# A change to a kernel

A Trainium2 kernel in Tile for eight cores. Each change is traced through the code before it is run; then its result is given, and at the end why.

## The inputs

From the reference program:

~~~python
kernel_name = 'mk_macaron_d1_jaxref_r4_876934'
~~~

The reference program's inputs, by name, type and shape, before any split over the cores:

~~~text
L0_attn_x: bfloat16 [2, 2048, 256]
L0_attn_W1_q: bfloat16 [512, 64]
L0_attn_W2_q: bfloat16 [512, 64]
L0_attn_W1_k: bfloat16 [256, 64]
L0_attn_W2_k: bfloat16 [256, 64]
L0_attn_W_v: bfloat16 [256, 256]
L0_attn_b_v: bfloat16 [256]
L0_attn_W_o: bfloat16 [256, 256]
L0_attn_b_o: bfloat16 [256]
L0_ffn_gate_w: bfloat16 [16, 256]
L0_ffn_gate_b: bfloat16 [16]
L0_ffn_We1: bfloat16 [16, 256, 128]
L0_ffn_be1: bfloat16 [16, 128]
L0_ffn_We2: bfloat16 [16, 128, 256]
L0_ffn_be2: bfloat16 [16, 256]
L0_ffn_We3: bfloat16 [16, 256, 128]
L0_ffn_be3: bfloat16 [16, 128]
L0_ffn_ws1: bfloat16 [256, 256]
L0_ffn_bs1: bfloat16 [256]
L0_ffn_ws2: bfloat16 [256, 256]
L0_ffn_bs2: bfloat16 [256]
L0_ffn_ws3: bfloat16 [256, 256]
L0_ffn_bs3: bfloat16 [256]
~~~

## The kernel

This version passes the check below.

~~~python
import numpy as np
import ml_dtypes
import concourse.bass as bass
import concourse.tile as tile
from concourse import mybir
BF = mybir.dt.bfloat16
F32 = mybir.dt.float32
AF = mybir.ActivationFunctionType
ALU = mybir.AluOpType
AX = mybir.AxisListType.X
ET = mybir.EngineType
PAIRS = [(0, 1), (0, 2), (0, 3), (1, 2), (1, 3), (2, 3)]
JSIGN = [1, -1, 1, 1, -1, 1]
GROUPS8 = [list(range(8))]
C0, C1 = 272, 256
def input_shard_spec():
    return {"L0_attn_x": ("core_a", None, None)}
def head_of(g, cq):
    jp, ip = g // 2, g % 2
    jj, ii = cq // 2, cq % 2
    return 4 * (2 * jp + jj) + 2 * ip + ii
def const_tables():
    bf = np.zeros((128, 128 * 3 + 1024 + 256), np.float32)
    bf[:, 0:128] = np.eye(128)
    row = np.arange(128)
    grp = np.where(row % 32 < 24, (row // 32) * 4 + (row % 32) // 6, -1 - row)
    bf[:, 128:256] = (grp[:, None] == grp[None, :]) * (grp[:, None] >= 0)
    bf[:, 256:384] = np.where(row[None, :] >= row[:, None], 3.0e38, 0.0)
    for wk, perm in ((0, False), (1, True)):
        sel = np.zeros((128, 4, 128), np.float32)
        for j in range(4):
            for i in range(4):
                for cc in range(6):
                    a, b = PAIRS[5 - cc if perm else cc]
                    roles = [(0, a), (1, b), (0, b), (1, a)]
                    if perm and JSIGN[cc] < 0:
                        roles = roles[2:] + roles[:2]
                    for ty, (s, f) in enumerate(roles):
                        sel[64 * s + 16 * j + 4 * i + f, ty, 32 * j + 6 * i + cc] = 1.0
        bf[:, 384 + 512 * wk:896 + 512 * wk] = sel.reshape(128, 512)
    for ip in range(2):
        for cq in range(4):
            for d in range(16):
                src = 16 * (4 * (cq // 2) + 2 * ip + cq % 2) + d
                bf[src, 1408 + 128 * ip + 32 * cq + d] = 1.0
    f = np.zeros((128, 144), np.float32)
    q = row % 32
    for i in range(4):
        f[:, i] = ((q >= 6 * i) & (q < 6 * i + 6)) * 6.0 ** -0.5
    f[:, 4:8] = 1.0
    f[:, 4] = 0.0
    f[:, 8] = q == 24
    f[:, 9] = 1e-5
    f[:, 10] = 0.5 * 17 * np.log(2.0)
    f[:, 11:15] = row[:, None] == 32 * np.arange(4)[None, :] + 16
    f[:, 16:144] = np.eye(128)
    return bf.astype(ml_dtypes.bfloat16), f
class K:
    def __init__(self, tc, ins, outs, ctx):
        self.tc, self.nc = tc, tc.nc
        self.ins = {k[3:]: v for k, v in ins.items()}
        self.out = outs[0]
        nc = tc.nc
        self.pid = nc.partition_id()
        self.r = nc.snap(self.pid % 4)
        self.b4 = (self.pid // 4) * 4
        P = lambda name, bufs, **kw: ctx.enter_context(tc.tile_pool(name=name, bufs=bufs, **kw))
        self.cst = P("cst", 1)
        self.wk = P("wk", 2)
        self.exq = P("exq", 4)
        self.ps = P("ps", 2, space=bass.MemoryType.PSUM)
    def psA(self):
        return self.ps.tile([128, 2, 512], F32, name="A", tag="A", bufs=2)
    def psO(self):
        return self.ps.tile([128, 512], F32, name="O", tag="O", bufs=1)
    def psM(self, dt=F32):
        return self.ps.tile([128, 512 if dt == F32 else 1024], dt, name="M", tag="M", bufs=3)
    def load(self):
        nc, I, c = self.nc, self.ins, self.cst
        x, r = I["attn_x"], self.r
        bfn, fn = const_tables()
        cb_d = nc.inline_tensor(bfn, name="cstb_dram")
        cf_d = nc.inline_tensor(fn, name="cstf_dram")
        self.xc = c.tile([128, 4, 256], BF, name="xc")
        self.xh = c.tile([128, 256], BF, name="xh")
        nc.vector.memset(self.xh[:], 0.0)
        x4 = x[0].rearrange("(T m r i) d -> T r m i d", m=4, r=4, i=32)
        ld = lambda eng, T: eng.dma_start(out=self.xc[:, T, :], in_=x4[T, bass.ds(r, 1)].rearrange("o m i d -> (o m) i d"))
        ld(nc.sync, 0)
        ld(nc.scalar, 1)
        nc.sync.dma_start(
            out=self.xh[1:16, :],
            in_=x[0, 127:127 + 15 * 128, :].rearrange("(m t) d -> m t d", t=128)[:, bass.ds(r * 32, 1), :].rearrange("m o d -> m (o d)"),
        )
        nc.scalar.dma_start(out=self.xh[0:1, :], in_=x[0][bass.ds((r * 32 + 127) % 128, 1), :])
        ld(nc.sync, 2)
        ld(nc.scalar, 3)
        self.tab(False)
        cb = c.tile([128, 1664], BF, name="cstb")
        cf = c.tile([128, 144], F32, name="cstf")
        nc.gpsimd.dma_start(out=cb[:, 0:384], in_=cb_d[:, 0:384])
        nc.gpsimd.dma_start(out=cf[:], in_=cf_d[:, :])
        self.gnat = c.tile([16, 256], BF, name="gnat")
        nc.scalar.dma_start(out=self.gnat[:], in_=I["ffn_gate_w"][:, :])
        self.gb = c.tile([128, 16], BF, name="gb")
        nc.scalar.dma_start(out=self.gb[:], in_=I["ffn_gate_b"].rearrange("(o e) -> o e", o=1).broadcast_to([128, 16]))
        self.ident, self.G, self.tri = cb[:, 0:128], cb[:, 128:256], cb[:, 256:384]
        self.selq, self.selk = cb[:, 384:896], cb[:, 896:1408]
        self.selo = [cb[:, 1408:1536], cb[:, 1536:1664]]
        self.im, self.hm4, self.e24 = cf[:, 0:4], cf[:, 4:8], cf[:, 8:9]
        self.eps, self.lnsc, self.dsel, self.identf = cf[:, 9:10], cf[:, 10:11], cf[:, 11:15], cf[:, 16:144]
        self.bst = c.tile([36, 128], BF, name="bst")
        nc.sync.dma_start(out=self.bst[0:16, :], in_=I["ffn_be1"][:, :])
        nc.sync.dma_start(out=self.bst[16:32, :], in_=I["ffn_be3"][:, :])
        nc.gpsimd.dma_start(out=self.bst[32:34, :], in_=I["ffn_bs1"].rearrange("(s i) -> s i", s=2))
        nc.gpsimd.dma_start(out=self.bst[34:36, :], in_=I["ffn_bs3"].rearrange("(s i) -> s i", s=2))
        nc.gpsimd.dma_start(out=cb[:, 384:1664], in_=cb_d[:, 384:1664])
        self.wnat = c.tile([128, 3, 2, 128], BF, name="wnat")
        for s, nm in ((0, "W1"), (1, "W2")):
            nc.gpsimd.dma_start(out=self.wnat[:, 2, :, 64 * s:64 * s + 64], in_=I[f"attn_{nm}_k"].rearrange("(p k) e -> p k e", k=2))
            for h in range(2):
                nc.gpsimd.dma_start(out=self.wnat[:, h, :, 64 * s:64 * s + 64],
                                    in_=I[f"attn_{nm}_q"][256 * h:256 * h + 256].rearrange("(p k) e -> p k e", k=2))
        self.wo = c.tile([128, 2, 256], BF, name="wo")
        nc.gpsimd.dma_start(out=self.wo[:], in_=I["attn_W_o"].rearrange("(k p) e -> p k e", k=2))
        self.ws1 = c.tile([128, 2, 256], BF, name="ws1")
        self.ws3 = c.tile([128, 2, 256], BF, name="ws3")
        self.ws2 = c.tile([128, 2, 256], BF, name="ws2")
        nc.sync.dma_start(out=self.ws1[:], in_=I["ffn_ws1"].rearrange("(p k) i -> p k i", k=2))
        nc.sync.dma_start(out=self.ws3[:], in_=I["ffn_ws3"].rearrange("(p k) i -> p k i", k=2))
        self.w1, self.w3, self.w2 = [], [], []
        for q in range(4):
            for nm, lst in (("1", self.w1), ("3", self.w3)):
                t = c.tile([128, 4, 2, 128], BF, name=f"w{nm}_{q}")
                nc.sync.dma_start(out=t[:], in_=I["ffn_We" + nm][4 * q:4 * q + 4].rearrange("e (p k) i -> p e k i", k=2))
                lst.append(t)
            if q == 0:
                nc.sync.dma_start(out=self.ws2[:], in_=I["ffn_ws2"].rearrange("(s p) d -> p s d", s=2))
            t = c.tile([128, 4, 256], BF, name=f"w2_{q}")
            nc.sync.dma_start(out=t[:], in_=I["ffn_We2"][4 * q:4 * q + 4].rearrange("e i d -> i e d"))
            self.w2.append(t)
        self.be2a = c.tile([128, 256], BF, name="be2a")
        nc.vector.memset(self.be2a[:], 0.0)
        nc.sync.dma_start(out=self.be2a[0:16, :], in_=I["ffn_be2"][:, :])
        nc.sync.dma_start(out=self.be2a[16:17, :], in_=I["ffn_bs2"].rearrange("(o d) -> o d", o=1))
        self.wv = c.tile([128, 2, 256], BF, name="wv")
        nc.sync.dma_start(out=self.wv[:], in_=I["attn_W_v"].rearrange("(p k) e -> p k e", k=2))
        self.bv = c.tile([128, 2, 1], BF, name="bv")
        nc.sync.dma_start(out=self.bv[:], in_=I["attn_b_v"].rearrange("(k p o) -> p k o", k=2, o=1))
        self.bo = c.tile([128, 2], BF, name="bo")
        nc.sync.dma_start(out=self.bo[:], in_=I["attn_b_o"].rearrange("(p k) -> p k", k=2))
        self.cbt = [c.tile([128, 5, 128], BF, name=f"cbt{w}") for w in range(2)]
        self.warm = c.tile([128, 512], BF, name="warm")
        nc.vector.memset(self.warm[:], 0.0)
        self.ones = c.tile([128, 128], BF, name="ones")
        nc.vector.memset(self.ones[:], 1.0 / 256.0)
        nc.vector.memset(self.cbt[0][:], 0.0)
        nc.vector.memset(self.cbt[0][:, :, 16:17], 1.0)
        for i in range(16):
            wp = self.psA()
            nc.tensor.matmul(wp[:, 0, 0:512], lhsT=self.ones[:], rhs=self.warm[:], start=True, stop=True)
        self.va = []
        for ch in range(2):
            va = c.tile([128, 8, 16, 32], BF, name=f"va{ch}")
            nc.gpsimd.memset(va[:], 0.0)
            nc.gpsimd.memset(va[:, :, :, 16:17], 1.0)
            self.va.append(va)
        nc.gpsimd.memset(self.cbt[1][:], 0.0)
        nc.gpsimd.memset(self.cbt[1][:, :, 16:17], 1.0)
    def prep_ffn(self):
        nc, c = self.nc, self.cst
        self.gT = c.tile([128, 2, 16], BF, name="gT")
        pt = self.psM(BF)
        for k in range(2):
            nc.tensor.transpose(pt[:, 16 * k:16 * k + 16], self.gnat[:, k::2], self.ident[0:16, 0:16])
        nc.vector.tensor_copy(self.gT[:].rearrange("p k e -> p (k e)"), pt[:, 0:32])
        pt = self.psM(BF)
        nc.tensor.transpose(pt[:, 0:36], self.bst[:, :], self.ident[0:36, 0:36])
        self.bias = c.tile([128, 36], F32, name="bias")
        nc.vector.tensor_copy(self.bias[:], pt[:, 0:36])
        self.mask = c.tile([128, 32], BF, name="mask")
        nc.vector.tensor_copy(self.mask[:], self.tri[:, bass.ds(self.r * 32, 32)])
        self.hm = c.tile([128, 1], F32, name="hm")
        nc.vector.tensor_copy(self.hm[:], self.hm4[:, bass.ds(self.r, 1)])
    def prep_attn(self):
        nc, c = self.nc, self.cst
        self.W = []
        for w in range(3):
            Wt = c.tile([128, 2, 4, 128], BF, name=f"Wext{w}")
            pt = self.psM(BF)
            for k in range(2):
                nc.tensor.transpose(pt[:, 128 * k:128 * k + 128], self.wnat[:, w, k, :], self.ident)
            nt = self.wk.tile([128, 256], BF, name="natT", tag="natT")
            nc.scalar.copy(nt[:], pt[:, 0:256])
            for k in range(2):
                pm = self.psM()
                nc.tensor.matmul(pm[:], lhsT=nt[:, 128 * k:128 * k + 128], rhs=self.selk if w == 2 else self.selq, start=True, stop=True)
                nc.scalar.copy(Wt[:, k].rearrange("p a b -> p (a b)"), pm[:])
            self.W.append(Wt)
        self.wop = c.tile([128, 4, 256], BF, name="wop")
        for g in range(4):
            pm = self.psM()
            nc.tensor.matmul(pm[:, 0:256], lhsT=self.selo[g % 2], rhs=self.wo[:, g // 2, :], start=True, stop=True)
            nc.scalar.copy(self.wop[:, g, :], pm[:, 0:256])
        pt = self.psM()
        for kc in range(2):
            for hc in range(2):
                nc.tensor.matmul(pt[:, kc:kc + 1], lhsT=self.wo[:, hc, kc::2], rhs=self.bv[:, hc, :],
                                 start=(hc == 0), stop=(hc == 1))
        self.bot = c.tile([128, 2], F32, name="bot")
        nc.vector.tensor_tensor(self.bot[:], pt[:, 0:2], self.bo[:], ALU.add)
    def tab(self, silu):
        self.nc.scalar.preload_act_table_set("silu_and_others" if silu else "natural_log_exp_and_others")
    def ln1(self):
        nc, wk, c = self.nc, self.wk, self.cst
        st = c.tile([128, 5, 6], F32, name="l1st")
        mv = c.tile([128, 5, 2], F32, name="l1mv")
        rs = c.tile([128, 5], F32, name="l1rs")
        nb = c.tile([128, 5], F32, name="l1nb")
        src = [self.xh[:]] + [self.xc[:, t, :] for t in range(4)]
        for t in range(5):
            nc.vector.bn_stats(st[:, t, :], src[t])
            nc.vector.bn_aggr(mv[:, t, :], st[:, t, :])
        nc.scalar.activation(rs[:], mv[:, :, 1], AF.Ln, bias=self.eps)
        nc.scalar.activation(rs[:], rs[:], AF.Exp, scale=-0.5)
        nc.vector.scalar_tensor_tensor(nb[:], mv[:, :, 0], -1.0, rs[:], ALU.mult, ALU.mult)
        self.xT = c.tile([128, 2, 528], BF, name="xT")
        self.xn1 = c.tile([128, 2, 528], BF, name="xn1")
        xt = c.tile([128, 5, 256], BF, name="l1x")
        for t in range(5):
            nc.vector.tensor_scalar(xt[:, t, :], src[t], rs[:, t:t + 1], nb[:, t:t + 1], ALU.mult, ALU.add)
        for dst, get in ((self.xn1, lambda t: xt[:, t, :]), (self.xT, lambda t: src[t])):
            for t in range(5):
                w = 16 if t == 0 else 128
                o = 0 if t == 0 else 128 * t - 112
                pt = self.psM(BF)
                for k in range(2):
                    nc.tensor.transpose(pt[:, w * k:w * k + w], get(t)[0:w, k::2], self.ident[0:w, 0:w])
                eng = nc.vector.tensor_copy if dst is self.xn1 else nc.scalar.copy
                eng(dst[:, :, o:o + w], pt[:, 0:2 * w].rearrange("p (k t) -> p k t", k=2))
    def ln_T(self, xb, xsrc, n, name, bg=False):
        nc = self.nc
        mean = self.psM()
        for k in range(2):
            nc.tensor.matmul(mean[:, 0:n], lhsT=self.ones[:], rhs=xb[:, k, :], start=(k == 0), stop=(k == 1))
        d = self.wk.tile([128, 2 * 272], F32, name="ln_d", tag="ln_d", bufs=1)[:, 0:2 * n].rearrange("p (k t) -> p k t", k=2)
        nc.vector.tensor_tensor(d, xsrc, mean[:, 0:n].unsqueeze(1).broadcast_to([128, 2, n]), ALU.subtract)
        sq = self.wk.tile([128, 2 * 272], BF, name="ln_sq", tag="ln_sq", bufs=1)[:, 0:2 * n].rearrange("p (k t) -> p k t", k=2)
        if bg:
            nc.vector.tensor_tensor(sq, d, d, ALU.mult)
        else:
            yield
            nc.scalar.activation(sq, d, AF.Square)
        var = self.psM()
        for k in range(2):
            nc.tensor.matmul(var[:, 0:n], lhsT=self.ones[:], rhs=sq[:, k, :], start=(k == 0), stop=(k == 1))
        for _ in range(3 if bg else 1):
            yield
        rs = self.wk.tile([128, 272], F32, name="ln_rs", tag="ln_rs", bufs=1)[:, 0:n]
        nc.scalar.activation(rs, var[:, 0:n], AF.Ln, bias=self.eps)
        nc.scalar.activation(rs, rs, AF.Exp, scale=-0.5)
        xn = self.cst.tile([128, 2, n], BF, name=name)
        nc.vector.tensor_tensor(xn[:], d, rs.unsqueeze(1).broadcast_to([128, 2, n]), ALU.mult)
        self.xn = xn
    def gate(self, xn, n, cbt, nm, bg=False):
        nc, wk = self.nc, self.wk
        starts = list(range(n % 128, n, 128))
        if n % 128:
            starts = [0] + starts
        NT = len(starts)
        lg = self.psM()
        for ti, s in enumerate(starts):
            for k in range(2):
                nc.tensor.matmul(lg[:, 16 * ti:16 * ti + 16], lhsT=xn(k)[:, s:s + 128], rhs=self.gT[:, k, :],
                                 start=(ti == 0 and k == 0), stop=(k == 1), skip_group_check=True)
        T = lambda nm_, *sh: wk.tile([128, NT, *sh], F32, name=nm_, tag=f"{nm_}{NT}", bufs=1)
        V = nc.vector
        b16 = lambda ap: ap.unsqueeze(2).broadcast_to([128, NT, 16])
        lg3 = lg[:, 0:16 * NT].rearrange("p (t e) -> p t e", e=16)
        mx = T("g_mx")
        V.reduce_max(mx[:], lg3, axis=AX)
        ex = T("g_ex", 16)
        V.tensor_tensor(ex[:], lg3, b16(mx[:]), ALU.subtract)
        if bg:
            yield
            yield
        nc.scalar.activation(ex[:], ex[:], AF.Exp)
        sm = T("g_sm")
        V.reduce_sum(sm[:], ex[:], axis=AX)
        V.reciprocal(sm[:], sm[:])
        pr = T("g_pr", 16)
        V.tensor_tensor(pr[:], ex[:], b16(sm[:]), ALU.mult)
        sc = T("g_sc", 16)
        V.tensor_tensor(sc[:], pr[:], self.gb[:].unsqueeze(1).broadcast_to([128, NT, 16]), ALU.add)
        s2 = sc[:].rearrange("p t (g h f) -> p (t g) h f", h=2, f=2)
        m2 = T("g_m2", 4, 2)[:].rearrange("p t g h -> p (t g) h")
        a2 = T("g_a2", 4, 2)[:].rearrange("p t g h -> p (t g) h")
        V.tensor_tensor(m2, s2[:, :, :, 0], s2[:, :, :, 1], ALU.max)
        V.tensor_tensor(a2, s2[:, :, :, 0], s2[:, :, :, 1], ALU.add)
        t1 = T("g_t1", 4)[:].rearrange("p t g -> p (t g)")
        gs = T("g_gs", 4)[:].rearrange("p t g -> p (t g)")
        V.tensor_tensor(t1, m2[:, :, 0], m2[:, :, 1], ALU.add)
        V.tensor_tensor(gs, a2[:, :, 0], a2[:, :, 1], ALU.max)
        V.tensor_tensor(gs, gs, t1, ALU.max)
        g2 = gs.rearrange("p (t h f) -> p t h f", h=2, f=2)
        M = T("g_M", 2)
        mm = T("g_mm", 2)
        V.tensor_tensor(M[:], g2[:, :, :, 0], g2[:, :, :, 1], ALU.max)
        V.tensor_tensor(mm[:], g2[:, :, :, 0], g2[:, :, :, 1], ALU.min)
        th = T("g_th")
        th2 = T("g_th2")
        V.tensor_tensor(th[:], M[:, :, 0], M[:, :, 1], ALU.min)
        V.tensor_tensor(th2[:], mm[:, :, 0], mm[:, :, 1], ALU.max)
        V.tensor_tensor(th[:], th[:], th2[:], ALU.max)
        kp = T("g_kp", 4)
        V.tensor_tensor(kp[:], gs.rearrange("p (t g) -> p t g", g=4), th[:].unsqueeze(2).broadcast_to([128, NT, 4]), ALU.is_ge)
        V.tensor_scalar(kp[:], kp[:], -1.0, 1e30, ALU.add, ALU.mult)
        sc4 = sc[:].rearrange("p t (g f) -> p (t g) f", f=4)
        V.tensor_tensor(sc4, sc4, kp[:].rearrange("p t g -> p (t g)").unsqueeze(2).broadcast_to([128, NT * 4, 4]), ALU.add)
        t8 = T("g_t8", 8)
        for ti in range(NT):
            V.max(t8[:, ti, :], sc[:, ti, :])
        V.tensor_tensor(sc[:], sc[:], t8[:, :, 1:2].broadcast_to([128, NT, 16]), ALU.is_ge)
        V.tensor_tensor(cbt[:, 0:NT, 0:16], sc[:], pr[:], ALU.mult)
        cT = self.cst.tile([128, n], BF, name=f"cT{nm}")
        pt = self.psM(BF)
        for ti, s in enumerate(starts):
            nc.tensor.transpose(pt[:, 128 * ti:128 * ti + 128], cbt[:, ti, :], self.ident)
        h = n % 128
        if h:
            V.tensor_copy(cT[:, 0:h], pt[:, 0:h])
        V.tensor_copy(cT[:, h:n], pt[:, 128 * NT - (n - h):128 * NT])
        cdr = nc.dram_tensor(f"cdr{nm}", [16, n], BF)
        nc.sync.dma_start(out=cdr[:, :], in_=cT[0:16, :])
        parts = [(C0, 528)] if n == 528 else [(0, n)]
        self.cB = [None] if n == 528 else []
        for a, b in parts:
            cB = self.cst.tile([128, 16 * 272], BF, name=f"cB{nm}_{a}", tag="cB0" if nm == "g2" or (nm == "g1" and a == 0) else "cB1")
            cB = cB[:, 0:16 * (b - a)].rearrange("p (e t) -> p e t", e=16)
            nc.sync.dma_start(out=cB, in_=cdr[:, a:b].unsqueeze(0).broadcast_to([128, 16, b - a]))
            self.cB.append(cB)
        self.cT = cT
    def experts(self, e):
        if e < 16:
            q, f = e // 4, e % 4
            return (lambda k: self.w1[q][:, f, k, :], lambda k: self.w3[q][:, f, k, :], lambda k: self.w2[q][:, f, k::2],
                    self.bias[:, e:e + 1], self.bias[:, 16 + e:17 + e])
        s = e - 16
        return (lambda k: self.ws1[:, k, 128 * s:128 * s + 128], lambda k: self.ws3[:, k, 128 * s:128 * s + 128],
                lambda k: self.ws2[:, s, k::2], self.bias[:, 32 + s:33 + s], self.bias[:, 34 + s:35 + s])
    ORDER = [16, 17] + list(range(16))
    def y_tiles(self, n):
        if n <= 256:
            t = self.psM()
            return [t[:, 0:n], t[:, 256:256 + n]], True
        return [self.psO()[:, 0:n], self.psM()[:, 0:n]], False
    def w2_mm(self, y, shared, e, first, g):
        W2 = self.experts(e)[2]
        for k in range(2):
            self.nc.tensor.matmul(y[k], lhsT=W2(k), rhs=g, start=first and (k == 0 or not shared), stop=False, skip_group_check=True)
    def w2_end(self, y, cT):
        for k in range(2):
            self.nc.tensor.matmul(y[k], lhsT=self.be2a[:, k::2], rhs=cT, start=False, stop=True, skip_group_check=True)
    def ffn_direct(self, xn, n, cT, cB):
        nc, wk = self.nc, self.wk
        y, shared = self.y_tiles(n)
        ws = []
        if cB is not None:
            WB = self.cst.tile([128, 18 * 256], BF, name="f_wb", tag="hb3")
        for e in self.ORDER:
            W1, W3, _, b1, b3 = self.experts(e)
            h = self.psA()
            for hi, W in ((0, W1), (1, W3)):
                for k in range(2):
                    nc.tensor.matmul(h[:, hi, 0:n], lhsT=W(k), rhs=xn(k), start=(k == 0), stop=(k == 1))
            s1 = wk.tile([128, 272], BF, name="f_s", tag="f_s", bufs=3)[:, 0:n]
            nc.scalar.activation(s1, h[:, 0, 0:n], AF.Silu, bias=b1)
            if cB is None:
                w = wk.tile([128, 272], BF, name="f_w", tag="f_w", bufs=4)[:, 0:n]
            else:
                w = WB[:, 256 * len(ws):256 * len(ws) + 256]
            nc.vector.scalar_tensor_tensor(w, h[:, 1, 0:n], b3, s1, ALU.add, ALU.mult)
            ws.append(w)
            if e < 16:
                g = wk.tile([128, 272], BF, name="f_g", tag="f_g", bufs=3)[:, 0:n]
                if cB is None:
                    cp = self.psM()
                    nc.tensor.matmul(cp[:, 0:n], lhsT=self.ident[:, e:e + 1].broadcast_to([128, 128]), rhs=cT, start=True, stop=True)
                    cs = wk.tile([128, 272], BF, name="f_c", tag="f_c", bufs=3)[:, 0:n]
                    nc.scalar.copy(cs, cp[:, 0:n])
                    nc.vector.tensor_tensor(g, w, cs, ALU.mult)
                else:
                    nc.vector.tensor_tensor(g, w, cB[:, e, :], ALU.mult)
            else:
                g = w
            self.w2_mm(y, shared, e, e == 16, g)
        self.w2_end(y, cT)
        return y
    def fb_h(self, xn, cB, wide):
        nc = self.nc
        n = 256
        H1 = self.cst.tile([128, 18 * 256], BF, name="fb_h1", tag="hb1")[:].rearrange("p (e t) -> p e t", e=18)
        H3 = self.cst.tile([128, 18 * 256], BF, name="fb_h3", tag="hb3")[:].rearrange("p (e t) -> p e t", e=18)
        self.H13 = H1, H3
        t = None
        for i, e in enumerate(self.ORDER):
            W1, W3, _, b1, b3 = self.experts(e)
            if wide:
                if i % 2 == 0:
                    t = self.psA()
                h = t[:, i % 2, :]
            else:
                h = self.psM()[:]
            for hi, W in ((0, W1), (1, W3)):
                for k in range(2):
                    nc.tensor.matmul(h[:, 256 * hi:256 * hi + n], lhsT=W(k), rhs=xn(k), start=(k == 0 and hi == 0),
                                     stop=(k == 1), skip_group_check=True)
            if wide:
                nc.scalar.activation(H1[:, i, :], h[:, 0:n], AF.Identity, bias=b1)
            else:
                nc.vector.tensor_scalar(H1[:, i, :], h[:, 0:n], b1, None, ALU.add)
            if e < 16:
                nc.vector.scalar_tensor_tensor(H3[:, i, :], h[:, 256:256 + n], b3, cB[:, e, :], ALU.add, ALU.mult)
            else:
                nc.vector.tensor_scalar(H3[:, i, :], h[:, 256:256 + n], b3, None, ALU.add)
            yield
    def fb_silu(self):
        nc = self.nc
        H1, H3 = self.H13
        self.tab(True)
        for a in range(0, 18, 9):
            nc.scalar.activation(H1[:, a:a + 9, :], H1[:, a:a + 9, :], AF.Silu)
        self.tab(False)
        for a in range(0, 18, 3):
            (nc.gpsimd if a % 2 else nc.vector).tensor_tensor(H3[:, a:a + 3, :], H1[:, a:a + 3, :], H3[:, a:a + 3, :], ALU.mult)
    def fb_w2(self, cT):
        H3 = self.H13[1]
        y, shared = self.y_tiles(256)
        for i, e in enumerate(self.ORDER):
            self.w2_mm(y, shared, e, e == 16, H3[:, i, :])
            if i % 3 == 2:
                yield
        self.w2_end(y, cT)
        self.y = y
    def resid(self, y, x, n, nm, bg=False):
        nc = self.nc
        x2 = self.cst.tile([128, 2, n], F32, name=nm)
        xb = self.wk.tile([128, 2 * 272], BF, name="r_b", tag="r_b")[:, 0:2 * n].rearrange("p (k t) -> p k t", k=2)
        for k in range(2):
            nc.vector.scalar_tensor_tensor(x2[:, k, :], y[k], 0.5, x[:, k, :], ALU.mult, ALU.add)
            if bg:
                nc.gpsimd.tensor_copy(xb[:, k, :], x2[:, k, :])
            else:
                nc.scalar.copy(xb[:, k, :], x2[:, k, :])
        return x2, xb
    def ext_norm(self, srcs, out, bg=False):
        nc, wk = self.nc, self.wk
        nt = len(srcs) * 2
        pr = []
        for hi in range(2):
            p = self.psM()
            for half in range(2):
                a = 0
                for (Wt, xs) in srcs:
                    for k in range(2):
                        nc.tensor.matmul(p[:, 256 * half:256 * half + 256], lhsT=Wt[:, k, 2 * hi + half, :], rhs=xs(k),
                                         start=(a == 0 and half == 0), stop=(a == nt - 1), skip_group_check=True)
                        a += 1
            a = wk.tile([128, 256], F32, name="e_a", tag="e_a", bufs=2)
            if not bg:
                yield
            (nc.vector.tensor_copy if bg else nc.scalar.copy)(a[:], p[:, 0:256])
            m = wk.tile([128, 256], F32, name="e_m", tag="e_m", bufs=2)
            nc.vector.tensor_tensor(m[:], a[:], p[:, 256:512], ALU.mult)
            pr.append(m)
        L = wk.tile([128, 256], F32, name="e_L", tag="e_L", bufs=1)
        nc.vector.tensor_tensor(L[:], pr[0][:], pr[1][:], ALU.subtract)
        sq = wk.tile([128, 256], BF, name="e_sq", tag="e_sq", bufs=2)
        if bg:
            nc.vector.tensor_tensor(sq[:], L[:], L[:], ALU.mult)
        else:
            yield
            nc.scalar.activation(sq[:], L[:], AF.Square)
        n2 = self.psM()
        nc.tensor.matmul(n2[:, 0:256], lhsT=self.G, rhs=sq[:], start=True, stop=True)
        rn = wk.tile([128, 256], F32, name="e_rn", tag="e_rn", bufs=1)
        nc.vector.tensor_scalar(rn[:], n2[:, 0:256], 1e-24, 2.0 ** 17, ALU.max, ALU.mult)
        for _ in range(5 if bg else 1):
            yield
        nc.scalar.activation(rn[:], rn[:], AF.Ln)
        nc.scalar.activation(rn[:], rn[:], AF.Exp, scale=-0.5, bias=self.lnsc)
        nc.vector.tensor_tensor(out, L[:], rn[:], ALU.mult)
    def qkv_send(self, c, xn, bg=False):
        nc, tc, wk = self.nc, self.tc, self.wk
        h = 16 if c == 0 else 0
        pay = self.cst.tile([128, 768], BF, name=f"pay{c}")
        xo = xn[:, :, h:h + 256]
        nc.gpsimd.tensor_copy(pay[:, 256:768].rearrange("p (k t) -> p k t", k=2), xo)
        xs = lambda k: xn[:, k, h:h + 256]
        yield from self.ext_norm([(self.W[2], xs)], pay[:, 0:256], bg)
        recv = self.cst.tile([128, 6144], BF, name=f"recv{c}", tag=f"r{c}")[:].rearrange("p (s f) -> p s f", s=8)
        with tc.collective(replica_groups=GROUPS8, shared_outs=[recv], sems=1) as cc:
            (s,) = cc.sems
            cc.remote_dma_broadcast_einops(recv, pay[:], remote_sem=s, repeat="R p f -> S p R f")
            cc.wait_inc(s, 16, acquire=[recv])
        self.recv = recv
    def q_ext(self, c, xn, bg=False):
        nc, wk = self.nc, self.wk
        h = 16 if c == 0 else 0
        xs = lambda k: xn[:, k, h:h + 256]
        if c == 0:
            self.halo = self.cst.tile([128, 2, 16], BF, name="halo")
            nc.vector.tensor_copy(self.halo[:], xn[:, :, 0:16])
            nc.vector.tensor_scalar(self.halo[:, :, 0:1], self.halo[:, :, 0:1], self.hm[:], None, ALU.mult)
        xp = wk.tile([128, 2, 8, 32], BF, name="xp", tag="xp", bufs=1)
        for k in range(2):
            nc.vector.tensor_copy(xp[:, k, :, 1:32], xs(k).rearrange("p (m i) -> p m i", i=32)[:, :, 0:31])
        nc.vector.tensor_copy(xp[:, :, :, 0], self.halo[:, :, 8 * c:8 * c + 8])
        lq = wk.tile([128, 256], F32, name="lq", tag="lq", bufs=1)
        yield from self.ext_norm([(self.W[0], xs), (self.W[1], lambda k: xp[:, k].rearrange("p m i -> p (m i)"))], lq[:], bg)
        qp = self.cst.tile([128, 4, 256], BF, name=f"qp{c}")
        for i in range(4):
            (nc.gpsimd if bg else nc.vector).tensor_scalar(qp[:, i, :], lq[:], self.im[:, i:i + 1], None, ALU.mult)
        self.qp[c] = qp
    def kv_recv(self, c, recv):
        nc = self.nc
        kT = self.cst.tile([128, 8, 4, 32], BF, name=f"kT{c}")
        xa = self.cst.tile([128, 2, 8, 4, 32], BF, name=f"xa{c}", tag="xa")
        src = recv[:, bass.ds(self.b4, 4), :]
        nc.vector.tensor_scalar(kT[:], src[:, :, 0:256].rearrange("p r (m i) -> p m r i", i=32), self.e24, None, ALU.add)
        for k in range(2):
            nc.vector.tensor_copy(xa[:, k], src[:, :, 256 + 256 * k:512 + 256 * k].rearrange("p r (m i) -> p m r i", i=32))
        va = self.va[c]
        for mp in range(4):
            pv = self.psM()
            for mi in range(2):
                for k in range(2):
                    nc.tensor.matmul(pv[:, 256 * mi:256 * mi + 256], lhsT=xa[:, k, 2 * mp + mi].rearrange("p r i -> p (r i)"), rhs=self.wv[:, k, :],
                                     start=(k == 0 and mi == 0), stop=(k == 1), skip_group_check=True)
            nc.vector.tensor_copy(va[:, 2 * mp:2 * mp + 2, :, 0:16], pv[:].rearrange("p (m h d) -> p m h d", m=2, d=16))
        return kT
    def attn(self, c):
        nc, wk = self.nc, self.wk
        qp = self.qp[c]
        at = self.cst.tile([128, 4, 256], BF, name=f"at{c}")
        self.at = at
        d = 8 * c
        packs = [[m] for m in range(d)] + [[d], [d + 1, d + 7], [d + 2, d + 6], [d + 3, d + 5], [d + 4]]
        steps = [(g, ms) for gp in range(2) for part in (packs[:d], packs[d:]) for g in (2 * gp, 2 * gp + 1) for ms in part]
        N = len(steps)
        Ss, Ps, Os = {}, {}, {}
        def widths(ms):
            o = 0
            for m in ms:
                q0 = max(0, 32 * (m - d))
                yield m, q0, 256 - q0, o
                o += 256 - q0
        def scores(i):
            g, ms = steps[i]
            jp, ip = g // 2, g % 2
            S = Ss[i] = self.psA()
            for m, q0, n, o in widths(ms):
                for jj in range(2):
                    j = 2 * jp + jj
                    nc.tensor.matmul(S[:, jj, 2 * o:2 * o + 2 * n].rearrange("p (a q) -> p a q", a=2),
                                     lhsT=self.kT[m // 8][32 * j:32 * j + 32, m % 8].rearrange("p r i -> p (r i)"),
                                     rhs=qp[32 * j:32 * j + 32, 2 * ip:2 * ip + 2, q0:256], start=True, stop=True)
        def expo(i):
            g, ms = steps[i]
            S = Ss.pop(i)
            w = 2 * sum(n for _, _, n, _ in widths(ms))
            P = Ps[i] = self.exq.tile([128, 2, 512], BF, name="P", tag="P")
            nc.scalar.activation(P[:, :, 0:w], S[:, :, 0:w], AF.Exp)
            for m, q0, n, o in widths(ms):
                if m >= d:
                    pv = P[:, :, 2 * o:2 * o + 2 * n].rearrange("p a (b q) -> p a b q", b=2)[:, :, :, 0:32]
                    nc.vector.tensor_tensor(pv, pv, self.mask[:].unsqueeze(1).unsqueeze(1).broadcast_to([128, 2, 2, 32]), ALU.min)
        def pv(i):
            g, ms = steps[i]
            P = Ps.pop(i)
            if ms is packs[0] and g % 2 == 0:
                Os[0] = self.psO()
            O = Os[0][:, 256 * (g % 2):256 * (g % 2) + 256]
            for m, q0, n, o in widths(ms):
                for cq in range(4):
                    nc.tensor.matmul(O[32 * cq:32 * cq + 32, q0:256], lhsT=self.va[m // 8][:, m % 8, head_of(g, cq), :],
                                     rhs=P[:, cq // 2, 2 * o + n * (cq % 2):2 * o + n * (cq % 2) + n],
                                     start=(m == 0 and g % 2 == 0), stop=(ms is packs[-1] and m == ms[-1]),
                                     tile_position=(0, 32 * cq), skip_group_check=True)
            if ms is packs[-1]:
                Ob = wk.tile([128, 256], F32, name="Ob", tag="Ob")
                nc.vector.tensor_copy(Ob[:], O)
                db = self.psM()
                for t in range(2):
                    nc.tensor.matmul(db[:, 256 + 4 * t:260 + 4 * t], lhsT=Ob[:, 128 * t:128 * t + 128], rhs=self.dsel,
                                     start=(t == 0), stop=True, skip_group_check=True)
                rd = wk.tile([128, 8], F32, name="rd", tag="rd")
                nc.vector.reciprocal(rd[:], db[:, 256:264])
                rb = wk.tile([128, 256], F32, name="rb", tag="rb", bufs=1)
                nc.vector.tensor_copy(rb[:].rearrange("p (t d) -> p t d", d=32), rd[:].unsqueeze(2).broadcast_to([128, 8, 32]))
                for t in range(2):
                    nc.tensor.matmul(db[:, 128 * t:128 * t + 128], lhsT=rb[:, 128 * t:128 * t + 128],
                                     rhs=self.identf, start=False, stop=True, skip_group_check=True)
                nc.vector.tensor_tensor(at[:, g, :], Ob[:], db[:, 0:256], ALU.mult)
        scores(0)
        scores(1)
        for i in range(N):
            expo(i)
            if i + 2 < N:
                scores(i + 2)
            if i >= 1:
                pv(i - 1)
            yield
        pv(N - 1)
    def out_proj(self, c, at, x2):
        nc = self.nc
        h = 16 if c == 0 else 0
        x3 = self.cst.tile([128, 2, 256], F32, name=f"x3_{c}")
        for k in range(2):
            po = self.psM()
            for g in range(4):
                nc.tensor.matmul(po[:, 0:256], lhsT=self.wop[:, g, k::2], rhs=at[:, g, :], start=(g == 0), stop=(g == 3))
            nc.vector.scalar_tensor_tensor(x3[:, k, :], po[:, 0:256], self.bot[:, k:k + 1], x2[:, k, h:h + 256], ALU.add, ALU.add)
        xb = self.wk.tile([128, 2 * 272], BF, name="r_b", tag="r_b")[:, 0:512].rearrange("p (k t) -> p k t", k=2)
        nc.vector.tensor_copy(xb, x3[:])
        return x3, xb
    def finish(self, c, y, x3):
        nc, tc = self.nc, self.tc
        x4 = self.wk.tile([128, 2, 256], BF, name="x4", tag="x4", bufs=1)
        for k in range(2):
            nc.vector.scalar_tensor_tensor(x4[:, k, :], y[k], 0.5, x3[:, k, :], ALU.mult, ALU.add)
        ob = self.cst.tile([128, 2, 128, 2], BF, name=f"ob{c}")
        pt = self.psM(BF)
        for t in range(2):
            for k in range(2):
                nc.tensor.transpose(pt[:, 256 * t + 128 * k:256 * t + 128 * k + 128], x4[:, k, 128 * t:128 * t + 128], self.ident)
        for t in range(2):
            nc.vector.tensor_copy(ob[:, t].rearrange("p d k -> p k d"), pt[:, 256 * t:256 * t + 256].rearrange("p (k d) -> p k d", k=2))
        ev = self.cst.tile([128, 6144], BF, name=f"ev{c}", tag="r0" if c else "r1")[:, 0:4096].rearrange("p (s f) -> p s f", s=8)
        obf = ob[:].rearrange("p t d k -> p (t d k)")
        with tc.collective(replica_groups=GROUPS8, shared_outs=[ev], sems=1) as cc:
            (s,) = cc.sems
            cc.remote_dma_broadcast_einops(ev, obf, remote_sem=s, repeat="R p f -> S p R f")
            cc.wait_inc(s, 16, acquire=[ev])
        o6 = self.out.rearrange("b (t m r i) d -> t b m i r d", t=4, m=4, r=4, i=32)
        for b in range(2):
            for t in range(2):
                for m in range(4):
                    eng = nc.sync if (c == 0 or m % 2 == 0) else nc.scalar
                    eng.dma_start(out=o6[2 * c + t, b, m], in_=ev[32 * m:32 * m + 32, 4 * b:4 * b + 4, 256 * t:256 * t + 256])
    def chain0(self, xb, x2, recv):
        yield from self.ln_T(xb, x2[:], C0, "xn2_0")
        xn = self.xn
        yield from self.qkv_send(0, xn)
        recv[0] = self.recv
        yield from self.q_ext(0, xn)
    def bg_first(self, xb, x2, recv):
        yield from self.ln_T(xb, x2[:], 256, "xn2_1", bg=True)
        xn = self.xn
        yield from self.q_ext(1, xn, bg=True)
        yield from self.qkv_send(1, xn, bg=True)
        recv[1] = self.recv
    def bg_second(self, recv):
        yield
        x3, xb = self.out_proj(0, self.at0, self.x2[0])
        yield
        yield from self.ln_T(xb, x3[:], 256, "xn3_0", bg=True)
        xn = self.xn
        yield
        yield from self.gate(lambda k: xn[:, k, :], 256, self.cbt[1], "g2", bg=True)
        cT, cB = self.cT, self.cB[0]
        yield
        self.kT[1] = self.kv_recv(1, recv[1])
        for _ in range(5):
            yield
        yield from self.fb_h(lambda k: xn[:, k, :], cB, False)
        yield
        yield
        self.fb_silu()
        yield
        yield from self.fb_w2(cT[:])
        yield
        self.finish(0, self.y, x3)
    @staticmethod
    def drain(gen):
        for _ in gen:
            pass
    def run(self):
        nc, tc = self.nc, self.tc
        self.qp, self.kT, self.x2 = {}, {}, {}
        with tc.manual_schedule(engines={ET.Activation}):
            self.load()
            self.body()
    def body(self):
        self.prep_ffn()
        self.ln1()
        self.prep_attn()
        self.drain(self.gate(lambda k: self.xn1[:, k, :], 528, self.cbt[0], "g1"))
        cT1, cB1 = self.cT, self.cB
        recv = {}
        self.tab(True)
        y = self.ffn_direct(lambda k: self.xn1[:, k, 0:C0], C0, cT1[:, 0:C0], None)
        self.tab(False)
        x2, xb = self.resid(y, self.xT[:, :, 0:C0], C0, "x2_0")
        self.x2[0] = x2
        fbh = self.fb_h(lambda k: self.xn1[:, k, C0:528], cB1[1], True)
        for _ in self.chain0(xb, x2, recv):
            next(fbh, None)
            next(fbh, None)
        self.drain(fbh)
        self.fb_silu()
        self.drain(self.fb_w2(cT1[:, C0:528]))
        x2, xb = self.resid(self.y, self.xT[:, :, C0:528], 256, "x2_1", bg=True)
        self.x2[1] = x2
        self.kT[0] = self.kv_recv(0, recv[0])
        bg = self.bg_first(xb, x2, recv)
        for _ in self.attn(0):
            next(bg, None)
        self.at0 = self.at
        self.drain(bg)
        bg = self.bg_second(recv)
        for _ in self.attn(1):
            next(bg, None)
        at1 = self.at
        self.drain(bg)
        x3, xb = self.out_proj(1, at1, self.x2[1])
        self.drain(self.ln_T(xb, x3[:], 256, "xn3_1"))
        xn = self.xn
        self.drain(self.gate(lambda k: xn[:, k, :], 256, self.cbt[0], "g3"))
        self.tab(True)
        y = self.ffn_direct(lambda k: xn[:, k, :], 256, self.cT[:], self.cB[0])
        self.finish(1, y, x3)
def kernel(tc, ins, outs):
    import contextlib
    with contextlib.ExitStack() as ctx:
        K(tc, ins, outs, ctx).run()
~~~

## The check

Each version is built for the chip and then run in the instruction-level simulator with its race detector on. The run must end, and the outputs must be finite and agree with the reference within bounds. A version can fail by a data race, a semaphore race, a deadlock, NaN or inf, wrong values, a read of memory that it has not written, or a refusal by the build. The simulator fills memory that was never written with NaN and refuses most reads of bytes that still belong to an earlier tile. Tile gives a tile its slot at its first write; tiles of one tag take their slots in the order in which the code first writes them, while other ready work may be reordered; a deadlock over slots is found when the kernel is built.

## Change 1, to the kernel above

~~~diff
--- before.py
+++ after.py
@@ -243,9 +243,9 @@
         mean = self.psM()
         for k in range(2):
             nc.tensor.matmul(mean[:, 0:n], lhsT=self.ones[:], rhs=xb[:, k, :], start=(k == 0), stop=(k == 1))
-        d = self.wk.tile([128, 2 * 272], F32, name="ln_d", tag="ln_d", bufs=1)[:, 0:2 * n].rearrange("p (k t) -> p k t", k=2)
+        d = self.wk.tile([128, 2 * 272], F32, name="ln_d", tag="ln_d")[:, 0:2 * n].rearrange("p (k t) -> p k t", k=2)
         nc.vector.tensor_tensor(d, xsrc, mean[:, 0:n].unsqueeze(1).broadcast_to([128, 2, n]), ALU.subtract)
-        sq = self.wk.tile([128, 2 * 272], BF, name="ln_sq", tag="ln_sq", bufs=1)[:, 0:2 * n].rearrange("p (k t) -> p k t", k=2)
+        sq = self.wk.tile([128, 2 * 272], BF, name="ln_sq", tag="ln_sq")[:, 0:2 * n].rearrange("p (k t) -> p k t", k=2)
         if bg:
             nc.vector.tensor_tensor(sq, d, d, ALU.mult)
         else:
@@ -256,7 +256,7 @@
             nc.tensor.matmul(var[:, 0:n], lhsT=self.ones[:], rhs=sq[:, k, :], start=(k == 0), stop=(k == 1))
         for _ in range(3 if bg else 1):
             yield
-        rs = self.wk.tile([128, 272], F32, name="ln_rs", tag="ln_rs", bufs=1)[:, 0:n]
+        rs = self.wk.tile([128, 272], F32, name="ln_rs", tag="ln_rs")[:, 0:n]
         nc.scalar.activation(rs, var[:, 0:n], AF.Ln, bias=self.eps)
         nc.scalar.activation(rs, rs, AF.Exp, scale=-0.5)
         xn = self.cst.tile([128, 2, n], BF, name=name)
@@ -361,12 +361,12 @@
     def w2_end(self, y, cT):
         for k in range(2):
             self.nc.tensor.matmul(y[k], lhsT=self.be2a[:, k::2], rhs=cT, start=False, stop=True, skip_group_check=True)
-    def ffn_direct(self, xn, n, cT, cB):
+    def ffn_direct(self, xn, n, cT, cB, late=False):
         nc, wk = self.nc, self.wk
         y, shared = self.y_tiles(n)
         ws = []
-        if cB is not None:
-            WB = self.cst.tile([128, 18 * 256], BF, name="f_wb", tag="hb3")
+        if late:
+            WB = self.cst.tile([128, 6144], BF, name="f_wb", tag="r1")
         for e in self.ORDER:
             W1, W3, _, b1, b3 = self.experts(e)
             h = self.psA()
@@ -375,7 +375,7 @@
                     nc.tensor.matmul(h[:, hi, 0:n], lhsT=W(k), rhs=xn(k), start=(k == 0), stop=(k == 1))
             s1 = wk.tile([128, 272], BF, name="f_s", tag="f_s", bufs=3)[:, 0:n]
             nc.scalar.activation(s1, h[:, 0, 0:n], AF.Silu, bias=b1)
-            if cB is None:
+            if not late:
                 w = wk.tile([128, 272], BF, name="f_w", tag="f_w", bufs=4)[:, 0:n]
             else:
                 w = WB[:, 256 * len(ws):256 * len(ws) + 256]
@@ -388,9 +388,9 @@
                     nc.tensor.matmul(cp[:, 0:n], lhsT=self.ident[:, e:e + 1].broadcast_to([128, 128]), rhs=cT, start=True, stop=True)
                     cs = wk.tile([128, 272], BF, name="f_c", tag="f_c", bufs=3)[:, 0:n]
                     nc.scalar.copy(cs, cp[:, 0:n])
-                    nc.vector.tensor_tensor(g, w, cs, ALU.mult)
+                    nc.gpsimd.tensor_tensor(g, w, cs, ALU.mult)
                 else:
-                    nc.vector.tensor_tensor(g, w, cB[:, e, :], ALU.mult)
+                    nc.gpsimd.tensor_tensor(g, w, cB[:, e, :], ALU.mult)
             else:
                 g = w
             self.w2_mm(y, shared, e, e == 16, g)
@@ -399,8 +399,8 @@
     def fb_h(self, xn, cB, wide):
         nc = self.nc
         n = 256
-        H1 = self.cst.tile([128, 18 * 256], BF, name="fb_h1", tag="hb1")[:].rearrange("p (e t) -> p e t", e=18)
-        H3 = self.cst.tile([128, 18 * 256], BF, name="fb_h3", tag="hb3")[:].rearrange("p (e t) -> p e t", e=18)
+        H1 = self.cst.tile([128, 6144], BF, name="fb_h1", tag="r0")[:, 0:4608].rearrange("p (e t) -> p e t", e=18)
+        H3 = self.cst.tile([128, 6144], BF, name="fb_h3", tag="r1")[:, 0:4608].rearrange("p (e t) -> p e t", e=18)
         self.H13 = H1, H3
         t = None
         for i, e in enumerate(self.ORDER):
@@ -470,10 +470,10 @@
             if not bg:
                 yield
             (nc.vector.tensor_copy if bg else nc.scalar.copy)(a[:], p[:, 0:256])
-            m = wk.tile([128, 256], F32, name="e_m", tag="e_m", bufs=2)
+            m = wk.tile([128, 256], F32, name="e_m", tag="e_m", bufs=4)
             nc.vector.tensor_tensor(m[:], a[:], p[:, 256:512], ALU.mult)
             pr.append(m)
-        L = wk.tile([128, 256], F32, name="e_L", tag="e_L", bufs=1)
+        L = wk.tile([128, 256], F32, name="e_L", tag="e_L", bufs=2)
         nc.vector.tensor_tensor(L[:], pr[0][:], pr[1][:], ALU.subtract)
         sq = wk.tile([128, 256], BF, name="e_sq", tag="e_sq", bufs=2)
         if bg:
@@ -483,7 +483,7 @@
             nc.scalar.activation(sq[:], L[:], AF.Square)
         n2 = self.psM()
         nc.tensor.matmul(n2[:, 0:256], lhsT=self.G, rhs=sq[:], start=True, stop=True)
-        rn = wk.tile([128, 256], F32, name="e_rn", tag="e_rn", bufs=1)
+        rn = wk.tile([128, 256], F32, name="e_rn", tag="e_rn", bufs=2)
         nc.vector.tensor_scalar(rn[:], n2[:, 0:256], 1e-24, 2.0 ** 17, ALU.max, ALU.mult)
         for _ in range(5 if bg else 1):
             yield
@@ -512,11 +512,11 @@
             self.halo = self.cst.tile([128, 2, 16], BF, name="halo")
             nc.vector.tensor_copy(self.halo[:], xn[:, :, 0:16])
             nc.vector.tensor_scalar(self.halo[:, :, 0:1], self.halo[:, :, 0:1], self.hm[:], None, ALU.mult)
-        xp = wk.tile([128, 2, 8, 32], BF, name="xp", tag="xp", bufs=1)
+        xp = wk.tile([128, 2, 8, 32], BF, name="xp", tag="xp")
         for k in range(2):
             nc.vector.tensor_copy(xp[:, k, :, 1:32], xs(k).rearrange("p (m i) -> p m i", i=32)[:, :, 0:31])
         nc.vector.tensor_copy(xp[:, :, :, 0], self.halo[:, :, 8 * c:8 * c + 8])
-        lq = wk.tile([128, 256], F32, name="lq", tag="lq", bufs=1)
+        lq = wk.tile([128, 256], F32, name="lq", tag="lq")
         yield from self.ext_norm([(self.W[0], xs), (self.W[1], lambda k: xp[:, k].rearrange("p m i -> p (m i)"))], lq[:], bg)
         qp = self.cst.tile([128, 4, 256], BF, name=f"qp{c}")
         for i in range(4):
@@ -648,19 +648,13 @@
                 for m in range(4):
                     eng = nc.sync if (c == 0 or m % 2 == 0) else nc.scalar
                     eng.dma_start(out=o6[2 * c + t, b, m], in_=ev[32 * m:32 * m + 32, 4 * b:4 * b + 4, 256 * t:256 * t + 256])
-    def chain0(self, xb, x2, recv):
-        yield from self.ln_T(xb, x2[:], C0, "xn2_0")
+    def chain(self, c, xb, x2, n, recv):
+        yield from self.ln_T(xb, x2[:], n, f"xn2_{c}")
         xn = self.xn
-        yield from self.qkv_send(0, xn)
-        recv[0] = self.recv
-        yield from self.q_ext(0, xn)
-    def bg_first(self, xb, x2, recv):
-        yield from self.ln_T(xb, x2[:], 256, "xn2_1", bg=True)
-        xn = self.xn
-        yield from self.q_ext(1, xn, bg=True)
-        yield from self.qkv_send(1, xn, bg=True)
-        recv[1] = self.recv
-    def bg_second(self, recv):
+        yield from self.qkv_send(c, xn)
+        recv[c] = self.recv
+        yield from self.q_ext(c, xn)
+    def bg_second(self):
         yield
         x3, xb = self.out_proj(0, self.at0, self.x2[0])
         yield
@@ -670,7 +664,6 @@
         yield from self.gate(lambda k: xn[:, k, :], 256, self.cbt[1], "g2", bg=True)
         cT, cB = self.cT, self.cB[0]
         yield
-        self.kT[1] = self.kv_recv(1, recv[1])
         for _ in range(5):
             yield
         yield from self.fb_h(lambda k: xn[:, k, :], cB, False)
@@ -699,26 +692,20 @@
         cT1, cB1 = self.cT, self.cB
         recv = {}
         self.tab(True)
-        y = self.ffn_direct(lambda k: self.xn1[:, k, 0:C0], C0, cT1[:, 0:C0], None)
+        ch = []
+        for c, (a, b) in enumerate(((0, C0), (C0, 528))):
+            y = self.ffn_direct(lambda k: self.xn1[:, k, a:b], b - a, cT1[:, a:b], cB1[c])
+            self.x2[c], xb = self.resid(y, self.xT[:, :, a:b], b - a, f"x2_{c}", bg=c == 0)
+            ch.append(self.chain(c, xb, self.x2[c], b - a, recv))
         self.tab(False)
-        x2, xb = self.resid(y, self.xT[:, :, 0:C0], C0, "x2_0")
-        self.x2[0] = x2
-        fbh = self.fb_h(lambda k: self.xn1[:, k, C0:528], cB1[1], True)
-        for _ in self.chain0(xb, x2, recv):
-            next(fbh, None)
-            next(fbh, None)
-        self.drain(fbh)
-        self.fb_silu()
-        self.drain(self.fb_w2(cT1[:, C0:528]))
-        x2, xb = self.resid(self.y, self.xT[:, :, C0:528], 256, "x2_1", bg=True)
-        self.x2[1] = x2
+        while ch:
+            ch = [g for g in ch if next(g, 0) is None]
         self.kT[0] = self.kv_recv(0, recv[0])
-        bg = self.bg_first(xb, x2, recv)
-        for _ in self.attn(0):
-            next(bg, None)
+        for i, _ in enumerate(self.attn(0)):
+            if i == 5:
+                self.kT[1] = self.kv_recv(1, recv[1])
         self.at0 = self.at
-        self.drain(bg)
-        bg = self.bg_second(recv)
+        bg = self.bg_second()
         for _ in self.attn(1):
             next(bg, None)
         at1 = self.at
@@ -728,7 +715,7 @@
         xn = self.xn
         self.drain(self.gate(lambda k: xn[:, k, :], 256, self.cbt[0], "g3"))
         self.tab(True)
-        y = self.ffn_direct(lambda k: xn[:, k, :], 256, self.cT[:], self.cB[0])
+        y = self.ffn_direct(lambda k: xn[:, k, :], 256, self.cT[:], self.cB[0], late=True)
         self.finish(1, y, x3)
 def kernel(tc, ins, outs):
     import contextlib
~~~

### Trace

1. Hunks in order. `ln_T`: `ln_d`, `ln_sq`, `ln_rs` go from 1 to 2 slots. `ffn_direct`: new `late` flag, `WB` moves from tag `hb3` to tag `r1`, `w` uses `f_w` unless `late`, and the gate product moves to `nc.gpsimd`. `fb_h`: `H1` and `H3` move to `r0` and `r1` as 6144-wide tiles. `ext_norm`: `e_m` 4, `e_L` 2, `e_rn` 2. `q_ext`: `xp` and `lq` 2. `chain` replaces `chain0` and `bg_first`. `bg_second` loses `kv_recv(1)`. `body` runs both direct FFNs, then both chains in lockstep, with `kv_recv(1)` inside attention 0. The last call passes `late=True`.

2. Names and shapes. For g1, n is 528, so `parts` is `[(C0, 528)]` and `self.cB` is `[None, cB]`. Trip c=0 gets `cB1[0]` = None, n=272, and takes the `cp` path. Trip c=1 gets a [128,16,256] view, n=256. The lambda over `a`, `b` is consumed inside `ffn_direct`, which is not a generator, so late binding does no harm. `chain(c, xb, self.x2[c], b - a, recv)` matches its signature. `at1`, `self.x2[1]` and `recv[1]` all have writers before their readers.

3. PSUM in the FFNs. At c=0, `y` holds the one O slot and one M slot; `cp` rotates through the other two M slots, each read by `nc.scalar.copy`. `resid` then reads `y` and frees both. At c=1, `y` is one shared M bank. With `shared` true, the start flag is raised only for e=16, k=0. The k=1 half finds its bits cleared and overwrites, which is the rule the Trainium skill gives in "PSUM — Partial Sum Buffer" for disjoint columns of one bank. No other group starts in that bank while `y` lives.

4. Is the GpSimd multiply legal? `g`, `w`, `cs` and `cB[:, e, :]` are all `wk` or `cst` tiles in SBUF; `cs` is the evacuated copy of `cp`. The PSUM operand `h[:, 1, 0:n]` stays on the vector engine. `resid` with bg true copies `x2` to `xb`, SBUF to SBUF. The exclusion of GpSimd from PSUM is therefore respected. `f_g` has 3 slots, and each is freed by the `w2_mm` of its own trip.

5. Activation tables. `tab(True)` precedes both FFNs. Between them the scalar engine runs Silu and copies only, including the c=1 `resid` copy; "ScalarE: Activation LUTs" in the Trainium skill puts copy in every set. The generators do not start until `next`, which comes after `tab(False)`, so Square, Ln and Exp run under the other set.

6. Lockstep of the chains. `next(g, 0) is None` keeps a generator that yielded and drops one that ended. Both are non-bg, so both have the same yields: two in `ln_T`, four in each `ext_norm`. Can `self.xn` be crossed? `self.xn = xn` ends `ln_T`, and `xn = self.xn` runs with no yield between. `self.recv` and `recv[c]` are likewise adjacent. `self.halo` is written by chain 0 in the same round, before chain 1 resumes and reads columns 8 to 15.

7. Slots in lockstep, round by round. Round 1: chain 0 writes `d`, chain 1 writes `d'`; two slots, both read until round 3. Round 2: `sq`, `var`, then `sq'`, `var'`, so two M slots are live. Round 3: chain 0 reads `var` into `rs`, finishes `xn`, then writes `p0`; live are `var'` and `p0`. Chain 1 frees `var'` and writes `p0'`. Round 4: chain 0 copies `p0` into `e_a`, makes `m0`, writes `p1`; chain 1 does the same. At most three M tiles overlap, and each displaced one has had its last reader earlier in the code.

8. Round 5: `m1` and `L`, then `m1'` and `L'`; four `e_m` slots hold m0, m0', m1, m1'. Round 6: `sq`, `n2`, `rn` for each chain, two slots each. Round 7: `out` is written, the collective is traced, and `q_ext` begins with `xp` and a new `p0`. The middle trip repeats the pattern with `lq` and `xp` at two slots. `e_a` has two slots and its tile is read at once by the multiply. No tile needs a slot whose last reader lies later, so the fixed scalar order closes no cycle. `r_b` holds `xb` of both chains in its two slots; each is read in round 1, before `out_proj` takes another.

9. Tags `r0` and `r1`, one slot each. `r0`: recv0, H1, ev1. `r1`: recv1, H3, ev0, WB. recv0 is last read by `kv_recv(0)` before attention 0. recv1 is last read by `kv_recv(1)` at i == 5; attention 0 has 2 × 2 × 5 = 20 steps, so that trip exists. `fb_h` writes H1 and H3 during or after attention 1, later in code than both.

10. H3 is read by `fb_w2`, drained before `finish(0)` writes ev0 in `r1`. H1 is read by `fb_silu`, before ev1. ev0 is read by the output DMAs, then WB is written in the last FFN. WB needs 18 × 256 = 4608 of 6144 columns.

11. Could a peer's remote write hit local data in these slots? Before H1 can overwrite recv0, `cc.wait_inc(s, 16, acquire=[recv])` precedes the reads in `kv_recv`, and the wait covers all arrivals, not only the four slices read. WB follows ev0's reads, which follow the same kind of wait. In the other direction, a peer's ev0 write while H3 is still read is governed by `shared_outs=[ev]`, through which the collective announces that its output is ready; ev0's slot is granted only after H3's release. The internals are not printed, but ev0 already followed recv1 in this slot.

12. Two broadcasts now sit close together. Each `tc.collective` asks for its own `sems=1`, with distinct `pay{c}` and recv tiles. Whether one physical semaphore can be handed to both is not printed. All cores trace them in the same order, and both receivers' slots are free.

13. `kv_recv(1)` inside attention 0 writes `xa` (one slot, the earlier tile read by `kv_recv(0)`'s matmuls) and `va[1]`, which attention 0 does not read. Its `pv` tiles rotate in M while attention holds M only for `db`. `kT[1]` precedes attention 1.

14. Space. `hb1` and `hb3` disappear, freeing 18432 bytes per partition. Growth is 2176 + 1088 + 1088 + 2048 + 1024 + 1024 + 1024 + 1024 = 10496 bytes, so the total falls.

15. Weighing. No fault followed from the printed lines. The riskiest access is a peer's ev0 broadcast into `r1`, where H3 now lives; it closes on `shared_outs=[ev]` with H3's last readers in `fb_w2` drained ahead of it. What remains is the closeness of the two broadcasts. The forecast is a pass.

Verdict before the run: it passes the check (chance of passing: 82 in 100).

### Result

The version passed the check.

## Why change 1 passed

A near version deadlocked:

~~~text
concourse.bass_interp.DeadlockException: Deadlock detected!
Tile ln_d_988 (needed by I-989, InstTensorTensor from kernel.py::247) is waiting for a slot of tag 'ln_d' (without tag= or offset=, a tile's tag is its name) of pool 'wk' (bufs=1); all of that tag's slots are held by ln_d_982.
If the tiles on a line above must be live at the same time, raise bufs= for their tag or give some of them another tag.
Core 0, ins I-995, InstActivation from kernel.py::253 deadlocked waiting for instruction I-989, InstTensorTensor from kernel.py::247 to complete in instruction I-995
[cut]
~~~

From that version to this one (the hunks that bear on the fault; 4 others are left out):

~~~diff
--- before.py
+++ after.py
@@ -244,7 +244,7 @@
         for k in range(2):
             nc.tensor.matmul(mean[:, 0:n], lhsT=self.ones[:], rhs=xb[:, k, :], start=(k == 0), stop=(k == 1))
-        d = self.wk.tile([128, 2 * 272], F32, name="ln_d", tag="ln_d", bufs=1)[:, 0:2 * n].rearrange("p (k t) -> p k t", k=2)
+        d = self.wk.tile([128, 2 * 272], F32, name="ln_d", tag="ln_d")[:, 0:2 * n].rearrange("p (k t) -> p k t", k=2)
         nc.vector.tensor_tensor(d, xsrc, mean[:, 0:n].unsqueeze(1).broadcast_to([128, 2, n]), ALU.subtract)
-        sq = self.wk.tile([128, 2 * 272], BF, name="ln_sq", tag="ln_sq", bufs=1)[:, 0:2 * n].rearrange("p (k t) -> p k t", k=2)
+        sq = self.wk.tile([128, 2 * 272], BF, name="ln_sq", tag="ln_sq")[:, 0:2 * n].rearrange("p (k t) -> p k t", k=2)
         if bg:
             nc.vector.tensor_tensor(sq, d, d, ALU.mult)
@@ -257,5 +257,5 @@
         for _ in range(3 if bg else 1):
             yield
-        rs = self.wk.tile([128, 272], F32, name="ln_rs", tag="ln_rs", bufs=1)[:, 0:n]
+        rs = self.wk.tile([128, 272], F32, name="ln_rs", tag="ln_rs")[:, 0:n]
         nc.scalar.activation(rs, var[:, 0:n], AF.Ln, bias=self.eps)
         nc.scalar.activation(rs, rs, AF.Exp, scale=-0.5)
@@ -471,8 +471,8 @@
                 yield
             (nc.vector.tensor_copy if bg else nc.scalar.copy)(a[:], p[:, 0:256])
-            m = wk.tile([128, 256], F32, name="e_m", tag="e_m", bufs=2)
+            m = wk.tile([128, 256], F32, name="e_m", tag="e_m", bufs=4)
             nc.vector.tensor_tensor(m[:], a[:], p[:, 256:512], ALU.mult)
             pr.append(m)
-        L = wk.tile([128, 256], F32, name="e_L", tag="e_L", bufs=1)
+        L = wk.tile([128, 256], F32, name="e_L", tag="e_L", bufs=2)
         nc.vector.tensor_tensor(L[:], pr[0][:], pr[1][:], ALU.subtract)
         sq = wk.tile([128, 256], BF, name="e_sq", tag="e_sq", bufs=2)
@@ -484,5 +484,5 @@
         n2 = self.psM()
         nc.tensor.matmul(n2[:, 0:256], lhsT=self.G, rhs=sq[:], start=True, stop=True)
-        rn = wk.tile([128, 256], F32, name="e_rn", tag="e_rn", bufs=1)
+        rn = wk.tile([128, 256], F32, name="e_rn", tag="e_rn", bufs=2)
         nc.vector.tensor_scalar(rn[:], n2[:, 0:256], 1e-24, 2.0 ** 17, ALU.max, ALU.mult)
         for _ in range(5 if bg else 1):
@@ -513,9 +513,9 @@
             nc.vector.tensor_copy(self.halo[:], xn[:, :, 0:16])
             nc.vector.tensor_scalar(self.halo[:, :, 0:1], self.halo[:, :, 0:1], self.hm[:], None, ALU.mult)
-        xp = wk.tile([128, 2, 8, 32], BF, name="xp", tag="xp", bufs=1)
+        xp = wk.tile([128, 2, 8, 32], BF, name="xp", tag="xp")
         for k in range(2):
             nc.vector.tensor_copy(xp[:, k, :, 1:32], xs(k).rearrange("p (m i) -> p m i", i=32)[:, :, 0:31])
         nc.vector.tensor_copy(xp[:, :, :, 0], self.halo[:, :, 8 * c:8 * c + 8])
-        lq = wk.tile([128, 256], F32, name="lq", tag="lq", bufs=1)
+        lq = wk.tile([128, 256], F32, name="lq", tag="lq")
         yield from self.ext_norm([(self.W[0], xs), (self.W[1], lambda k: xp[:, k].rearrange("p m i -> p (m i)"))], lq[:], bg)
         qp = self.cst.tile([128, 4, 256], BF, name=f"qp{c}")
~~~

The lockstep loop `ch = [g for g in ch if next(g, 0) is None]` steps two `chain` generators together, so two `ln_T` calls are open at once. Chain 0 writes `d` and stops at the yield before `nc.scalar.activation(sq, d, AF.Square)`; chain 1 then writes its own `d`. Chain 0's tile is still needed for `xn`, two rounds later. With `tag="ln_d"` and no `bufs=1`, pool `wk` gives its default of 2 slots, so both tiles are live without a wait.

The near version kept `bufs=1`. Its message names that: `ln_d_988` waits for the only slot, held by `ln_d_982`, and the activation I-995 waits for I-989, the subtraction that would write `ln_d_988`. Activation runs under `manual_schedule`, so its order is the code's. Line 253 is `nc.scalar.activation(sq, d, AF.Square)`, so I-995 is chain 1's Square. In the code it stands ahead of chain 0's Ln and Exp, on which the release of `ln_d_982` depends; the printed part of the message does not show that end of the cycle.

Tiles of both chains are also live across a yield in `e_L`, `e_rn` and `xp`, now at 2, and in `e_m`, now at 4, where code order needs three at once. `ln_sq`, `ln_rs` and `lq` are read out in the round that writes them, so their second slot is slack. The passing kernel had the smaller counts safely because `chain0` and `bg_first` ran one after the other. That a tile waits while another holds the only slot comes from the message; that the hold lasts until the holder's last access is Tile's rule for releasing a tile.

On a chip. No chip run of this version is shown, and a pass in the simulator leaves that open.

The trace in hindsight. The forecast was right. Steps 7 and 8 decided it by walking the slots round by round; the message confirms that two `ln_d` tiles must be live at once.

Step 6: "two in `ln_T`, four in each `ext_norm`" recounts correctly: one in each `hi` trip, one before Square, one before Ln.

Step 14: "Growth is" 10496 omits nothing: `e_m` adds 2048, `xp` 1024; the sum is correct, and 18432 freed is correct.

Step 7's "At most three M tiles overlap" holds as a bound; in code order two is the most.

Steps 11 and 12 rested on left-out lines: the collective's ready signal and semaphore choice. The pass settles both for the checker only. Step 11's "the wait covers all arrivals" fits 16 counts, 2 from each of 8 senders; `cc.wait_inc` itself holds no engine, but later accesses of `acquire=[recv]` wait for the count.

To carry over. When generators that ran one after another are stepped in lockstep, count for each tag the tiles live across yields and compare with `bufs`, most of all where one engine's order is fixed by `manual_schedule`.
